# A change to a kernel

A Trainium2 kernel in raw Bass. Each change is traced through the code before it is run; then its result is given, and at the end why.

## The inputs

From the reference program:

~~~python
kernel_name = 'mk_gnn_resnorm_d2_gnn_r32_3a46ba'
~~~

The reference program's inputs, by name, type and shape:

~~~text
x: float32 [50000, 160]
src: int32 [25000]
dst: int32 [25000]
edge_attr_16: float32 [25000, 16]
edge_attr_4: float32 [25000, 4]
edge_attr_64: float32 [25000, 64]
node_vec1: float32 [50000, 1]
L0_gnn_lin1_ws: float32 [64, 64]
L0_gnn_lin1_wv: float32 [32, 32]
L0_gnn_fc_w1: float32 [64, 64]
L0_gnn_fc_w2: float32 [64, 224]
L0_gnn_sc_ws: float32 [64, 96]
L0_gnn_sc_wv: float32 [32, 32]
L0_gnn_lin2_ws: float32 [96, 96]
L0_gnn_lin2_wv: float32 [128, 32]
L1_gnn_Wfc1: float32 [16, 64]
L1_gnn_Wfc2: float32 [64, 192]
L1_gnn_Wsc0: float32 [64, 64]
L1_gnn_Wsc1: float32 [32, 32]
L1_gnn_Wl1_0: float32 [64, 64]
L1_gnn_Wl1_1: float32 [32, 32]
L1_gnn_Wl2_s: float32 [96, 64]
L1_gnn_Wl2_v: float32 [96, 32]
L1_gnn_Wa: float32 [96, 1]
~~~

## The kernel

This version passes the check below. Parts that the changes do not touch are left out, as marked.

~~~python
import math
import numpy as np
import concourse.bass as bass
from concourse import mybir
from contextlib import ExitStack
F32 = mybir.dt.float32
I32 = mybir.dt.int32
ALU = mybir.AluOpType
ACT = mybir.ActivationFunctionType
P = 128
N, E = 50000, 25000
S, V = 64, 32
D = S + 3 * V
M = S + 2 * V
PAIR = 2 * P
NP = -(-E // PAIR)
T = 4
GROUP = T * P
NG = -(-N // GROUP)
N_PAD = NG * GROUP
ROWS = N_PAD + PAIR
H = 64
EPS = 1e-5
WARM = [6, 6]
LAYERS = [
# ... lines 26 to 28 left out
def wait_count(eng, sem, n):
    if not isinstance(n, int) or n > 0:
        eng.wait_ge(sem, n)
def run_stages(eng, base, count, depth, stages):
    assert (count - depth) % 4 == 0
    for k in range(base, base + depth):
        for lag, f in stages:
            if k - lag >= base:
                f(k - lag, k - lag - base, (k - lag) % 4)
    with eng.Fori(base + depth, base + count - 3, 4) as i:
        for r in range(4):
            for lag, f in stages:
                f(i + (r - lag), i + (r - lag - base), (base + depth + r - lag) % 4)
    for k in range(base + count, base + count + depth):
        for lag, f in stages:
            if k - lag < base + count:
                f(k - lag, k - lag - base, (k - lag) % 4)
def landed(j, turn, ring, per=16):
    return (j - turn) * (per // ring) + per
def stored(n, turn):
    return 16 * len(range(turn, n, 4))
def program(nc, A, out):
    ctx = ExitStack()
    with ctx:
        def sb(name, shape, dt=F32):
            return ctx.enter_context(nc.sbuf_tensor(name, shape, dt))
        def two(name, shape, dt=F32):
            return [sb(f"{name}{u}", shape, dt) for u in range(2)] * 2
        def four(name, shape, dt=F32):
            return [sb(f"{name}{u}", shape, dt) for u in range(4)]
        def sem(name):
            return ctx.enter_context(nc.semaphore(name))
        def sem2(name):
            return [sem(f"{name}{u}") for u in range(2)] * 2
        def sem4(name):
            return [sem(f"{name}{u}") for u in range(4)]
        def dram(name, shape):
            return nc.dram_tensor(name, shape, F32, kind="Internal").ap()
        x1_rows = dram("x1_rows", (N_PAD, D))
        table = [dram(f"table{l}", (ROWS, LAYERS[l]["ROW"])) for l in range(2)]
        ident = sb("ident", [P, P])
# ... lines 70 to 79 left out
        earlier = sb("earlier", [P, PAIR])
        spare_row = sb("spare_row", [P, NP, 2])
        spare_i = sb("spare_i", [P, NP, 2], I32)
        minus_half = sb("minus_half", [P, T])
        quarter = sb("quarter", [P, T])
        dst_all = sb("dst_all", [P, NP * 2], I32)
        attr_all = sb("attr_all", [P, NP * 2, 6])
        ea_all = sb("ea_all", [P, NP * 2, 6])
# ... lines 88 to 111 left out
        is_later = two("is_later", [P, 2])
        step = two("step", [P, 2])
        junk = sb("junk", [P, 3 * P])
        xT = four("xT", [M, GROUP])
        zT = four("zT", [T * V, P])
        x1g = four("x1g", [P, T, D])
        x1z = two("x1z", [P, T, V])
        tab = four("tab", [P, T, 192])
        gate = two("gate", [P, T, 96])
        res = four("res", [P, T, D])
        stats = two("stats", [P, T, 6])
        mean2, apart, squares, apart2, var_in, var_e, neg_mean = [
            sb(n, [P, T]) for n in ("mean2", "apart", "squares", "apart2", "var_in", "var_e", "neg_mean")]
        rstd = four("rstd", [P, T])
        shift = four("shift", [P, T])
        y = four("y", [P, T, D])
        small = two("small", [P, T, 4])
        W1 = LAYERS[1]["ROW"]
        tab1 = [t_[:, :, :].rearrange("p t c -> p (t c)")[:, 0:T * W1].rearrange("p (t c) -> p t c", c=W1) for t_ in tab]
        ps = ctx.enter_context(nc.psum_tensor("ps", [P, 8 * 512], F32))
        def bank(b, n=512):
            return ps[:, b * 512:b * 512 + n]
        xgT_ps = bank(0, 384).rearrange("p (k e) -> p k e", k=3)
# ... lines 135 to 137 left out
        midT_ps = bank(4, 768).rearrange("p (k e) -> p k e", k=6)
        o_ps = [bank(6, 2 * (L["SO"] + 128)).rearrange("p (t c) -> p t c", t=2) for L in LAYERS]
        sum_ps = [bank(7, 2 * L["ROW"]).rearrange("p (t c) -> p t c", t=2) for L in LAYERS]
        n0_ps = [ps[:, u * 1024:(u + 1) * 1024].rearrange("p (b c) -> p b c", b=2)[:, :, 0:384]
                 .rearrange("p b (t c) -> p b t c", t=2) for u in range(2)]
        x0_ps = [bank(4 + 2 * u).rearrange("p (t c) -> p t c", t=T) for u in range(2)]
        z0_ps = [bank(5 + 2 * u, T * V).rearrange("p (t c) -> p t c", t=T) for u in range(2)]
        x1T_ps = [bank(2 * u) for u in range(2)]
        z1T_ps = [bank(2 * u + 1, P) for u in range(2)]
        n1_ps = [ps[:, (2 + u) * 1024:(3 + u) * 1024].rearrange("p (b c) -> p b c", b=2)[:, :, 0:2 * D]
                 .rearrange("p b (t c) -> p b t c", t=2) for u in range(2)]
        n0_ps, x0_ps, z0_ps, x1T_ps, z1T_ps, n1_ps = [b * 2 for b in (n0_ps, x0_ps, z0_ps, x1T_ps, z1T_ps, n1_ps)]
        s_w = sem("weights_loaded")
        s_all = sem("edge_arrays_loaded")
        s_fill = sem("weights_cleared")
# ... lines 153 to 193 left out
        s_nxT = sem4("turned_x_loaded")
        s_nx = sem4("node_inputs_loaded")
        s_z1 = sem("self_connection_added")
        s_nT = sem("nodes_turned")
        s_nTsb = sem("nodes_turned_copied")
        s_np = sem("self_connection_done")
        s_xb = sem("x_turned_back")
        s_added = sem("table_row_added")
        s_scgate = sem("gates_scaled")
        s_gate = sem("gates_ready")
        s_f = sem("gated_ready")
        s_res = sem("residual_ready")
        s_bn = sem("stats_ready")
        s_p1, s_p2, s_p3, s_p4 = [sem(f"variance_step{n}") for n in range(4)]
        s_rstd = sem("rstd_ready")
        s_shift = sem("shift_ready")
        s_y = sem("y_ready")
        s_store = sem4("y_stored")
        s_q1 = sem("count_step1")
        s_q2 = sem("count_step2")
        s_q3 = sem("count_step3")
# ... lines 215 to 217 left out
        for l, (w1, w2, l1s, l1v, scs, scv) in enumerate([
                ("L0_gnn_fc_w1", "L0_gnn_fc_w2", "L0_gnn_lin1_ws", "L0_gnn_lin1_wv", "L0_gnn_sc_ws", "L0_gnn_sc_wv"),
                ("L1_gnn_Wfc1", "L1_gnn_Wfc2", "L1_gnn_Wl1_0", "L1_gnn_Wl1_1", "L1_gnn_Wsc0", "L1_gnn_Wsc1")]):
            R = LAYERS[l]["R"]
# ... lines 222 to 224 left out
            SG = LAYERS[l]["SG"]
# ... lines 226 to 243 left out
        for l, w in ((0, wv), (1, wv1)):
            SO = LAYERS[l]["SO"]
# ... lines 246 to 258 left out
        for l in range(2):
            SG = LAYERS[l]["SG"]
# ... lines 261 to 267 left out
        def _(sp):
            sp.dma_start(dst_all[:, :], A["dst_col"]).then_inc(s_all, 16)
            sp.dma_start(attr_all[:, :, :].rearrange("p a b -> p (a b)"), A["attr6"]).then_inc(s_all, 16)
            sp.dma_start(a_all[:, :, :].rearrange("p g t -> p (g t)"), A["a_node"]).then_inc(s_all, 16)
            sp.wait_ge(s_fill, 1)
            for dst, src in loads:
                sp.dma_start(dst, src).then_inc(s_w, 16)
            for l in range(2):
                base = l * NP
                def load_src(j, m, u):
                    wait_count(sp, s_gather[u], landed(j - 4, u, 4, 32))
                    sp.dma_start(src_i[u][:, :], A["src_col"][bass.ds(m, 1)].rearrange("a p t -> p (a t)")).then_inc(s_src[u], 16)
                def load_attr(j, m, u):
                    wait_count(sp, s_hid, j - 3)
                    R2 = 2 * LAYERS[l]["R"]
                    sp.dma_start(attrT[u][0:R2, :], A[f"attrT{l}"][bass.ds(m, 1)].rearrange("a k e -> k (a e)")).then_inc(s_attr[u], 16)
                def load_dst_row(j, m, u):
                    wait_count(sp, s_same, j - 3)
                    sp.dma_start(dst_row[u][:, :], A["dst_row"][bass.ds(m, 1), :].partition_broadcast(P)).then_inc(s_drow[u], 16)
                def clear_table1(j, m, u):
                    sp.dma_start(table[1][bass.ds(m * GROUP, GROUP), :].rearrange("(p t) c -> p (t c)", t=T),
                                 zeros[:, 0:T * LAYERS[1]["ROW"]]).then_inc(s_zero[1], 16)
                assert NP == NG
                run_stages(sp, base, NP, 10, [(0, load_src), (0, load_attr), (4, load_dst_row)] + [(4, clear_table1)] * (l == 0))
                W = LAYERS[l]["ROW"]
                def load_turned(g, m, u):
                    wait_count(sp, s_xb, g - 3)
                    sp.dma_start(xT[u][:, :], A["xT"][bass.ds(m, 1)].rearrange("a k n -> k (a n)")).then_inc(s_nxT[u], 16)
                    sp.dma_start(zT[u][:, :], A["zT"][bass.ds(m, 1)].rearrange("a k n -> k (a n)")).then_inc(s_nxT[u], 16)
                def load_x1(g, m, u):
                    wait_count(sp, s_z1, g - 3 - NG)
                    sp.sem_inc(s_sptick, 1)
                    sp.dma_start(x1g[u][:, :, :].rearrange("p t c -> p (t c)"),
                                 x1_rows[bass.ds(m * GROUP, GROUP), :].rearrange("(p t) c -> p (t c)", t=T)).then_inc(s_nxT[u], 32)
                def load_table(g, m, u):
                    if isinstance(m, int) and m == 0:
                        for v in range(2):
                            sp.wait_ge(s_scat[v], (l + 1) * NP * 16)
                    wait_count(sp, s_res, g - 3)
                    sp.sem_inc(s_sptick, 1)
                    sp.dma_start(tab[u][:, :, :].rearrange("p t c -> p (t c)")[:, 0:T * W],
                                 table[l][bass.ds(m * GROUP, GROUP), :].rearrange("(p t) c -> p (t c)", t=T)).then_inc(s_nx[u], 16)
                if l == 0:
                    run_stages(sp, 0, NG, 10, [(0, load_turned), (2, load_table)])
                    sp.dma_start(table[1][N_PAD:ROWS, :].rearrange("(p t) c -> p (t c)", p=P),
                                 zeros[:, 0:2 * LAYERS[1]["ROW"]]).then_inc(s_zero[1], 16)
                else:
                    for u in range(4):
                        sp.wait_ge(s_store[u], stored(NG, u))
                    run_stages(sp, NG, NG, 10, [(0, load_x1), (2, load_table)])
            for u in range(4):
                sp.wait_ge(s_store[u], stored(2 * NG, u))
        @block.gpsimd
        def _(pool):
            nc.gpsimd.memset(ident[:, :], 0.0)
            nc.gpsimd.memset(earlier[:, :], 1.0)
            nc.gpsimd.memset(minus_half[:, :], -0.5)
            nc.gpsimd.memset(quarter[:, :], 0.25)
            nc.gpsimd.iota(spare_i[:, :, :], pattern=[[0, NP], [P, 2]], base=N_PAD, channel_multiplier=1).then_inc(s_step, 1)
            pool.wait_ge(s_step, 1)
            nc.gpsimd.affine_select(out=ident[:, :], in_=ident[:, :], compare_op=ALU.not_equal, fill=1.0,
                                    base=0, pattern=[[-1, P]], channel_multiplier=1)
# ... lines 330 to 332 left out
            for l in range(2):
                rows, width = (A["x_rows"], D + 1) if l == 0 else (x1_rows, D)
                def gather(j, m, u):
                    wait_count(pool, s_xgT, j - 3)
                    if l == 0:
                        wait_count(pool, s_ea, j - 3)
                    pool.wait_ge(s_src[u], landed(j, u, 4))
                    pool.sem_inc(s_ptick, 1)
                    for t in range(2):
                        pool.indirect_dma_start(
                            out=xg[u][:, t, 0:width], out_offset=None, in_=rows,
                            in_offset=bass.IndirectOffsetOnAxis(ap=src_i[u][:, t:t + 1], axis=0)).then_inc(s_gather[u], 16)
                def scatter(j, m, u):
                    wait_count(pool, s_sumsb, j + 1)
                    wait_count(pool, s_row, j + 1)
                    wait_count(pool, s_scat[(u + 1) % 2], landed(j - 1, (u + 1) % 2, 2, 32))
                    if isinstance(j, int) and j == l * NP:
                        pool.wait_ge(s_zero[l], 16 * (25 if l == 0 else NG + 1))
                    pool.sem_inc(s_ptick, 1)
                    W = LAYERS[l]["ROW"]
                    for t in range(2):
                        pool.indirect_dma_start(
                            out=table[l], out_offset=bass.IndirectOffsetOnAxis(ap=row_i[u][:, t:t + 1], axis=0),
                            in_=sums[u][:, t, 0:W], in_offset=None, compute_op=ALU.add).then_inc(s_scat[u], 16)
                if l == 1:
                    for u in range(4):
                        pool.wait_ge(s_store[u], stored(NG, u))
                run_stages(pool, l * NP, NP, 10, [(0, gather), (7, scatter)])
                def powers(g, m, u):
                    st = stats[u]
                    tt, ts = nc.gpsimd.tensor_tensor, nc.gpsimd.tensor_scalar
                    pool.wait_ge(s_bn, g + 1)
                    wait_count(pool, s_y, g - 3)
                    tt(mean2[:, :], st[:, :, 1], st[:, :, 4], ALU.add)
                    tt(apart[:, :], st[:, :, 1], st[:, :, 4], ALU.subtract)
                    tt(squares[:, :], st[:, :, 2], st[:, :, 5], ALU.add).then_inc(s_p1, 1)
                    pool.wait_ge(s_p1, g + 1)
                    tt(apart2[:, :], apart[:, :], apart[:, :], ALU.mult)
                    ts(neg_mean[:, :], mean2[:, :], -0.5, None, ALU.mult)
                    ts(var_in[:, :], squares[:, :], 1.0 / D, EPS, ALU.mult, ALU.add).then_inc(s_p2, 1)
                    pool.wait_ge(s_p2, g + 1)
                    tt(apart2[:, :], apart2[:, :], quarter[:, :], ALU.mult).then_inc(s_p3, 1)
                    pool.wait_ge(s_p3, g + 1)
                    tt(var_e[:, :], var_in[:, :], apart2[:, :], ALU.add).then_inc(s_p4, 1)
                    pool.wait_ge(s_p4, g + 1)
                    tt(rstd[u][:, :], var_e[:, :], minus_half[:, :], ALU.pow).then_inc(s_rstd, 1)
                    pool.wait_ge(s_rstd, g + 1)
                    tt(shift[u][:, :], neg_mean[:, :], rstd[u][:, :], ALU.mult).then_inc(s_shift, 1)
                def factor(g, m, u):
                    tt = nc.gpsimd.tensor_tensor
                    tb, q = tab1[u], small[u]
                    pool.wait_ge(s_q2, g + 1 - NG)
                    a_of = a_all[:, bass.ds(m, 1), :].rearrange("p g t -> p (g t)")
                    tt(q[:, :, 1], a_of, q[:, :, 1], ALU.mult).then_inc(s_q3, 1)
                    pool.wait_ge(s_q3, g + 1 - NG)
                    tt(q[:, :, 2], q[:, :, 1], tb[:, :, 0], ALU.mult).then_inc(s_q4, 1)
                    pool.wait_ge(s_q4, g + 1 - NG)
                    tt(q[:, :, 3], q[:, :, 2], q[:, :, 1], ALU.mult).then_inc(s_q5, 1)
                def scale_gates(g, m, u):
                    pool.wait_ge(s_gate, g + 1)
                    a = a_all[:, bass.ds(m, 1), :].rearrange("p g t -> p (g t)").unsqueeze(2).to_broadcast([P, T, 96])
                    nc.gpsimd.tensor_tensor(gate[u][:, :, :], gate[u][:, :, :], a, ALU.mult).then_inc(s_scgate, 1)
                if l == 0:
                    run_stages(pool, 0, NG, 10, [(0, scale_gates), (3, powers)])
                else:
                    run_stages(pool, NG, NG, 6, [(0, factor), (1, powers)])
        @block.tensor
        def _(pe):
            mm, turn = nc.tensor.matmul, nc.tensor.transpose
            pe.wait_ge(s_scaled, 1)
            pe.wait_ge(s_pconst, 1)
            for l in range(2):
                L = LAYERS[l]
                SO, R2 = L["SO"], 2 * L["R"]
                def turn_x(j, m, u):
                    pe.wait_ge(s_gather[u], landed(j, u, 4, 32))
                    pe.wait_ge(s_xz, j + 1)
                    wait_count(pe, s_xgTsb, j)
                    for t in range(2):
                        turn(xgT_ps[:, t, :], xg[u][:, t, 0:M], ident[:, :])
                    turn(xgT_ps[0:2 * V, 2, :], xz[u][:, :, :], ident[:, :]).then_inc(s_xgT, 1)
                def hidden(j, m, u):
                    pe.wait_ge(s_attr[u], landed(j, u, 4))
                    wait_count(pe, s_hidsb, j)
                    mm(hidT_ps, fc1[l][0:R2, :], attrT[u][0:R2, :], start=True, stop=True).then_inc(s_hid, 1)
                def first_map(j, m, u):
                    pe.wait_ge(s_xgTsb, j + 1)
                    wait_count(pe, s_hs, j)
                    pe.wait_ge(s_hidsb, j + 1)
                    for t in range(2):
                        mm(h_ps[:, t, 0:M], xgT[u][:, t, :], lin1_m[l][:, :], start=True, stop=True)
                    mm(h_ps[:, :, M:D], xgT[u][0:2 * V, 2, :], lin1_z[l][:, :], start=True, stop=True).then_inc(s_h, 1)
                def edge_weights(j, m, u):
                    wait_count(pe, s_mid, j)
                    for t in range(2):
                        q = slice(t * H, (t + 1) * H)
                        last = mm(w_ps[l][:, t, :], hidT[u][q, :], fc2[l][q, :], start=True, stop=True)
                    last.then_inc(s_wd, 1)
                def turn_mid(j, m, u):
                    pe.wait_ge(s_mid, j + 1)
                    wait_count(pe, s_midTsb, j)
                    for c in range(2):
                        for t in range(2):
                            last = turn(midT_ps[:, 2 * c + t, :], mid[u][:, t, c * P:(c + 1) * P], ident[:, :])
                    if L["cross"]:
                        for t in range(2):
                            last = turn(midT_ps[0:96, 4 + t, :], mid[u][:, t, 256:352], ident[:, :])
                    last.then_inc(s_midT, 1)
# ... lines 441 to 453 left out
                def sum_pair(j, m, u):
                    pe.wait_ge(s_ms, j + 1)
                    pe.wait_ge(s_mv, j + 1)
                    pe.wait_ge(s_same, j + 1)
                    wait_count(pe, s_sumsb, j)
                    mm(sum_ps[l][:, 0, :], same0[u][:, :], msg[l][u][:, 0, :], start=True, stop=False)
                    mm(sum_ps[l][:, 0, :], same1[u][:, 0:P], msg[l][u][:, 1, :], start=False, stop=True)
                    mm(sum_ps[l][:, 1, :], same1[u][:, P:PAIR], msg[l][u][:, 1, :], start=True, stop=True).then_inc(s_sum, 1)
                if l == 1:
                    pe.wait_ge(s_res, NG)
                run_stages(pe, l * NP, NP, 10, [(1, first_map), (0, hidden), (1, edge_weights), (0, turn_x),
                                                (3, second_map), (2, turn_mid), (5, sum_pair)])
                def self_connection(o, z, u, w_m, w_z):
                    for t in range(T):
                        mm(o[:, t // 2, t % 2, 0:z], xT[u][:, t * P:(t + 1) * P], w_m[:, :], start=True, stop=True)
                    for b in range(2):
                        last = mm(o[:, b, :, z:z + V], zT[u][:, :], w_z[:, b * 2 * V:(b + 1) * 2 * V], start=True, stop=True)
                    last.then_inc(s_np, 1)
                def nodes0(g, m, u):
                    pe.wait_ge(s_nxT[u], landed(g, u, 4, 32))
                    wait_count(pe, s_added, g - 1)
                    self_connection(n0_ps[u], 160, u, self_m[0], self_z[0])
                def turn_back(g, m, u):
                    wait_count(pe, s_res, g - 1)
                    for t in range(T):
                        turn(x0_ps[u][:, t, :], xT[u][:, t * P:(t + 1) * P], ident[:, :])
                    turn(z0_ps[u].rearrange("p t c -> p (t c)"), zT[u][:, :], ident[:, :]).then_inc(s_xb, 1)
                def turn1(g, m, u):
                    pe.wait_ge(s_nxT[u], landed(g, u, 4, 32))
                    pe.wait_ge(s_xz, g + 1 + 2 * NP - NG)
                    wait_count(pe, s_nTsb, g - 1 - NG)
                    for t in range(T):
                        turn(x1T_ps[u][:, t * P:(t + 1) * P], x1g[u][:, t, 0:M], ident[:, :])
                    turn(z1T_ps[u], x1z[u][:, :, :], ident[:, :]).then_inc(s_nT, 1)
                def nodes1(g, m, u):
                    pe.wait_ge(s_nTsb, g + 1 - NG)
                    wait_count(pe, s_z1, g - 1 - NG)
                    self_connection(n1_ps[u], M, u, self_m[1], self_z[1])
                pe.wait_ge(s_sumsb, (l + 1) * NP)
                for _ in range(WARM[l]):
                    mm(ps[:, 0:512], ident[:, :], zeros[:, 0:512], start=True, stop=True)
                if l == 0:
                    run_stages(pe, 0, NG, 6, [(0, nodes0), (1, turn_back)])
                else:
                    run_stages(pe, NG, NG, 6, [(0, turn1), (1, nodes1)])
        @block.scalar
        def _(act):
# ... lines 501 to 507 left out
            for l in range(2):
                L = LAYERS[l]
                SO, W = L["SO"], L["ROW"]
                def copy_h(j, m, u):
                    act.wait_ge(s_h, j + 1)
                    if not (isinstance(j, int) and j == (l + 1) * NP - 1):
                        act.wait_ge(s_hid, j + 2)
                    wait_count(act, s_mid, j - 1)
                    copy(hs[u][:, :, 0:D], h_ps[:, :, :])
                    copy(hs[u][:, :, D:D + 2 * V], h_ps[:, :, S:S + 2 * V]).then_inc(s_hs, 1)
                def hidden_act(j, m, u):
                    act.wait_ge(s_hid, j + 1)
                    wait_count(act, s_wd, j - 1)
                    nc.scalar.activation(hidT[u][:, :], hidT_ps, ACT.Silu).then_inc(s_hidsb, 1)
                def copy_z(j, m, u):
                    act.wait_ge(s_gather[u], landed(j, u, 4, 32))
                    wait_count(act, s_xgT, j - 1)
                    copy(xz[u][:, :, :], xg[u][:, :, M:D]).then_inc(s_xz, 1)
                def copy_xT(j, m, u):
                    act.wait_ge(s_xgT, j + 1)
                    wait_count(act, s_h, j - 1)
                    copy(xgT[u][:, 0:2, :], xgT_ps[:, 0:2, :])
                    copy(xgT[u][0:2 * V, 2, :], xgT_ps[0:2 * V, 2, :]).then_inc(s_xgTsb, 1)
                def copy_message(j, m, u):
                    act.wait_ge(s_o, j + 1)
                    wait_count(act, s_sum, j - 1)
                    copy(msg[l][u][:, :, 0:SO], o_ps[l][:, :, 0:SO]).then_inc(s_ms, 1)
                def copy_midT(j, m, u):
                    act.wait_ge(s_midT, j + 1)
                    wait_count(act, s_o, j - 1)
                    last = copy(midT[u][:, 0:4, :], midT_ps[:, 0:4, :])
                    if L["cross"]:
                        last = copy(midT[u][0:96, 4:6, :], midT_ps[0:96, 4:6, :])
                    last.then_inc(s_midTsb, 1)
                def copy_sums(j, m, u):
                    act.wait_ge(s_sum, j + 1)
                    wait_count(act, s_scat[u], landed(j - 2, u % 2, 2, 32))
                    copy(sums[u][:, :, 0:W], sum_ps[l][:, :, :]).then_inc(s_sumsb, 1)
                run_stages(act, l * NP, NP, 10, [(0, copy_z), (1, copy_h), (0, hidden_act), (0, copy_xT),
                                                 (3, copy_message), (2, copy_midT), (5, copy_sums)])
                def gates(g, m, u):
                    act.wait_ge(s_added, g + 1)
                    wait_count(act, s_f, g - 1)
                    for t in range(T):
                        a = a_all[:, bass.ds(m, 1), t:t + 1].rearrange("p g t -> p (g t)")
                        last = nc.scalar.activation(gate[u][:, t, :], tab[u][:, t, 0:96], ACT.Sigmoid, scale=a)
                    last.then_inc(s_gate, 1)
                def copy_z1(g, m, u):
                    act.wait_ge(s_nxT[u], landed(g, u, 4, 32))
                    wait_count(act, s_nT, g - 1 - NG)
                    copy(x1z[u][:, :, :], x1g[u][:, :, M:D]).then_inc(s_xz, 1)
                def copy_nT(g, m, u):
                    act.wait_ge(s_nT, g + 1 - NG)
                    wait_count(act, s_np, g - 1)
                    copy(xT[u][:, :], x1T_ps[u])
                    copy(zT[u][:, :], z1T_ps[u]).then_inc(s_nTsb, 1)
                def normalise(g, m, u):
                    act.wait_ge(s_shift, g + 1)
                    wait_count(act, s_store[u], landed(g - 4, u, 4))
                    for t in range(T):
                        last = nc.scalar.activation(y[u][:, t, :], res[u][:, t, :], ACT.Identity,
                                                    scale=rstd[u][:, t:t + 1], bias=shift[u][:, t:t + 1])
                    last.then_inc(s_y, 1)
                def store(g, m, u):
                    act.wait_ge(s_y, g + 1)
                    act.sem_inc(s_atick, 1)
                    to = x1_rows if l == 0 else out
                    act.dma_start(to[bass.ds(m * GROUP, GROUP), :].rearrange("(p t) c -> p (t c)", t=T),
                                  y[u][:, :, :].rearrange("p t c -> p (t c)")).then_inc(s_store[u], 16)
                run_stages(act, l * NG, NG, 10, ([(0, gates)] if l == 0 else [(0, copy_z1), (1, copy_nT)]) + [(5, store), (4, normalise)])
        @block.vector
        def _(dve):
# ... lines 580 to 596 left out
            def planes(ap):
                return ap.rearrange("p t (i c) -> p t i c", c=V)
            for l in range(2):
                L = LAYERS[l]
                SO = L["SO"]
                def scale_attr(j, m, u):
                    dve.wait_ge(s_gather[u], landed(j, u, 4, 32))
                    at = bass.ds(m * 2, 2)
                    a = xg[u][:, :, D:D + 1].to_broadcast([P, 2, 6])
                    tt(ea_all[:, at, :], attr_all[:, at, :], a, ALU.mult).then_inc(s_ea, 1)
# ... lines 607 to 613 left out
                    def comp(k):
                        return ea_all[:, bass.ds(m * 2, 2), k:k + 3].unsqueeze(3).to_broadcast([P, 2, 3, V])
                    def e0(t):
                        return ea_all[:, bass.ds(m * 2 + t, 1), 0:1].rearrange("p a b -> p (a b)")
# ... lines 618 to 642 left out
                def message_vectors(j, m, u):
                    dve.wait_ge(s_ms, j + 1)
                    wait_count(dve, s_sum, j - 1)
                    e1 = ea_all[:, bass.ds(m * 2, 2), 1:4].unsqueeze(3).to_broadcast([P, 2, 3, V])
                    p32 = o_ps[l][:, :, SO + 3 * V:SO + 4 * V].unsqueeze(2).to_broadcast([P, 2, 3, V])
                    tt(planes(pe1[u][:, :, :]), p32, e1, ALU.mult).then_inc(s_pe1, 1)
                def message_sum(j, m, u):
                    dve.wait_ge(s_pe1, j + 1)
                    tt(msg[l][u][:, :, SO:SO + 3 * V], pe1[u][:, :, :], o_ps[l][:, :, SO:SO + 3 * V], ALU.add).then_inc(s_mv, 1)
                def compare(j, m, u):
                    dve.wait_ge(s_drow[u], landed(j, u, 4))
                    wait_count(dve, s_sum, j - 1)
                    def dst(t):
                        return dst_f[:, bass.ds(m * 2 + t, 1)]
                    nc.vector.tensor_scalar(same0[u][:, :], dst_row[u][:, 0:P], dst(0), None, ALU.is_equal)
                    nc.vector.tensor_scalar(same1[u][:, :], dst_row[u][:, :], dst(1), None, ALU.is_equal).then_inc(s_same, 1)
                def mark_later(j, m, u):
                    dve.wait_ge(s_same, j + 1)
                    dve.sem_inc(s_dtick, 1)
                    ttr = nc.vector.tensor_tensor_reduce
                    ttr(out=junk[:, 0:P], in0=same0[u][:, :], in1=earlier[:, P:PAIR], scale=1.0, scalar=0.0,
                        op0=ALU.mult, op1=ALU.max, accum_out=is_later[u][:, 0:1])
                    ttr(out=junk[:, P:], in0=same1[u][:, :], in1=earlier[:, :], scale=1.0, scalar=0.0,
                        op0=ALU.mult, op1=ALU.max, accum_out=is_later[u][:, 1:2]).then_inc(s_later, 1)
                def step_rows(j, m, u):
                    dve.wait_ge(s_later, j + 1)
                    tt(step[u][:, :], is_later[u][:, :], to_spare[:, bass.ds(m * 2, 2)], ALU.mult).then_inc(s_stepd, 1)
                def choose_rows(j, m, u):
                    wait_count(dve, s_scat[u], landed(j - 2, u % 2, 2, 32))
                    at = bass.ds(m * 2, 2)
                    if l == 0:
                        dve.wait_ge(s_stepd, j + 1)
                        tt(row_i[u][:, :], step[u][:, :], dst_f[:, at], ALU.add)
                        tt(row_all[:, at], step[u][:, :], dst_f[:, at], ALU.add).then_inc(s_row, 1)
                    else:
                        nc.vector.tensor_copy(row_i[u][:, :], row_all[:, at]).then_inc(s_row, 1)
# ... lines 679 to 682 left out
                else:
                    run_stages(dve, NP, NP, 10, [
                        (4, message_vectors), (4, compare), (4, message_sum), (1, products), (5, choose_rows)])
                def add_table(g, m, u):
                    dve.wait_ge(s_np, g + 1)
                    dve.wait_ge(s_nx[u], landed(g, u, 4))
                    t4 = tab[u][:, :, :].rearrange("p (b t) c -> p b t c", b=2)
                    tt(t4, n0_ps[u], t4, ALU.add).then_inc(s_added, 1)
                def gated0(g, m, u):
                    dve.wait_ge(s_scgate, g + 1)
                    wait_count(dve, s_y, g - 3)
                    tt(res[u][:, :, 0:S], tab[u][:, :, 0:S], gate[u][:, :, 0:S], ALU.mult)
                    tt(planes(res[u][:, :, S:D]), planes(tab[u][:, :, 96:192]),
                       gate[u][:, :, S:96].unsqueeze(2).to_broadcast([P, T, 3, V]), ALU.mult).then_inc(s_f, 1)
                def residual0(g, m, u):
                    dve.wait_ge(s_f, g + 1)
                    dve.wait_ge(s_xb, g + 1)
                    tt(res[u][:, :, 0:M], res[u][:, :, 0:M], x0_ps[u], ALU.add)
                    tt(res[u][:, :, M:D], res[u][:, :, M:D], z0_ps[u], ALU.add).then_inc(s_res, 1)
                def residual1(g, m, u):
                    tb, q = tab1[u], small[u]
                    dve.wait_ge(s_nx[u], landed(g, u, 4))
                    wait_count(dve, s_res, g - 1)
                    nc.vector.tensor_scalar(q[:, :, 0], tb[:, :, 161], 1.0, None, ALU.max).then_inc(s_q1, 1)
                    dve.wait_ge(s_np, g + 1)
                    wait_count(dve, s_y, g - 3)
                    def self_connection(t):
                        a = a_all[:, bass.ds(m, 1), t:t + 1].rearrange("p g t -> p (g t)")
                        return stt(res[u][:, t, :], n1_ps[u][:, t // 2, t % 2, :], a, x1g[u][:, t, :], ALU.mult, ALU.add)
                    self_connection(0)
                    dve.wait_ge(s_q1, g + 1 - NG)
                    nc.vector.reciprocal(q[:, :, 1], q[:, :, 0]).then_inc(s_q2, 1)
                    for t in range(1, T):
                        last = self_connection(t)
                    last.then_inc(s_z1, 1)
                def table_row1(g, m, u):
                    dve.wait_ge(s_z1, g + 1 - NG)
                    dve.wait_ge(s_q5, g + 1 - NG)
                    for t in range(T):
                        last = stt(res[u][:, t, :], tab1[u][:, t, 1:161], small[u][:, t, 3:4], res[u][:, t, :], ALU.mult, ALU.add)
                    last.then_inc(s_res, 1)
                def stats_of(g, m, u):
                    dve.wait_ge(s_res, g + 1)
                    wait_count(dve, s_shift, g - 1)
                    for t in range(T):
                        last = nc.vector.bn_stats(stats[u][:, t, :], res[u][:, t, :])
                    last.then_inc(s_bn, 1)
                if l == 0:
                    run_stages(dve, 0, NG, 6, [(2, gated0), (0, add_table), (2, residual0), (3, stats_of)])
                else:
                    run_stages(dve, NG, NG, 6, [(0, residual1), (1, stats_of), (0, table_row1)])
_WEIGHTS = [
# ... lines 735 to 737 left out
def kernel(**inputs):
# ... lines 739 to 745 left out
    turned = padded.reshape(NG, P, T, D).transpose(0, 3, 2, 1).reshape(NG, D, GROUP)
    a_node = np.zeros(N_PAD, a.dtype)
    a_node[:N] = a[:, 0]
    def edges(v, fill=0):
        p = np.full((NP * PAIR,) + v.shape[1:], fill, v.dtype)
        p[:E] = v
        return p.reshape((NP, 2, P) + v.shape[1:])
    src, dst = edges(g["src"]), edges(g["dst"], N)
    attr = edges(g["edge_attr_4"])[..., [0, 1, 2, 3, 1, 2]]
    arrays = {
        "x_rows": np.concatenate([planar, a], 1),
        "xT": turned[:, :M], "zT": turned[:, M:].reshape(NG, V, T, P).transpose(0, 2, 1, 3).reshape(NG, T * V, P),
        "a_node": a_node.reshape(NG, P, T).transpose(1, 0, 2).reshape(P, NG * T),
        "src_col": src.transpose(0, 2, 1),
        "dst_col": dst.transpose(2, 0, 1).reshape(P, NP * 2),
# ... lines 761 to 768 left out
    aps = {k[3:]: nc.dram_tensor(k, v.shape, mybir.dt.from_np(v.dtype), kind="ExternalInput").ap()
           for k, v in arrays.items()}
    out = nc.dram_tensor("out_rows", (N_PAD, D), F32, kind="ExternalOutput").ap()
# ... lines 772 to 776 left out
~~~

## The check

Each version is built for the chip and then run in the instruction-level simulator with its race detector on. The run must end, and the outputs must be finite and agree with the reference within bounds. A version can fail by a data race, a semaphore race, a deadlock, NaN or inf, wrong values, a read of memory that it has not written, or a refusal by the build. The simulator fills memory that was never written with NaN and refuses most reads of bytes that still belong to an earlier tile. The race detector takes semaphore waits and drains, with what follows from them, as order. Queue order serves between TensorE's matmuls and transposes, except in the row-tile case below; on another engine it does not order a compute instruction's write after an earlier compute instruction's read, whatever the distance. It also counts as data races, when nothing orders them, two engines on one PSUM bank and 32-partition quadrant, reads included; two matmuls from different row tiles of one tiling mode into one bank and quadrant; and two Pool instructions in which different Q7 cores both read or both write the same 16 partitions, the cores being counted from each operand's start partition. A wait on an engine's compute instruction covers its earlier compute instructions. Most reads of SBUF or PSUM bytes last written under another tensor's name are refused, padding included.

## Change 1, to the kernel above

~~~diff
--- before.py
+++ after.py
@@ -80,8 +80,7 @@
         earlier = sb("earlier", [P, PAIR])
         spare_row = sb("spare_row", [P, NP, 2])
         spare_i = sb("spare_i", [P, NP, 2], I32)
-        minus_half = sb("minus_half", [P, T])
-        quarter = sb("quarter", [P, T])
+        minus_half = sb("minus_half", [P, 2 * T])
         dst_all = sb("dst_all", [P, NP * 2], I32)
         attr_all = sb("attr_all", [P, NP * 2, 6])
         ea_all = sb("ea_all", [P, NP * 2, 6])
@@ -112,18 +111,22 @@
         is_later = two("is_later", [P, 2])
         step = two("step", [P, 2])
         junk = sb("junk", [P, 3 * P])
-        xT = four("xT", [M, GROUP])
-        zT = four("zT", [T * V, P])
+        xzT = four("xzT", [P, GROUP + P])
+        xT = [w[0:M, 0:GROUP] for w in xzT]
+        zT = [w[0:T * V, GROUP:GROUP + P] for w in xzT]
         x1g = four("x1g", [P, T, D])
         x1z = two("x1z", [P, T, V])
         tab = four("tab", [P, T, 192])
         gate = two("gate", [P, T, 96])
         res = four("res", [P, T, D])
-        stats = two("stats", [P, T, 6])
-        mean2, apart, squares, apart2, var_in, var_e, neg_mean = [
-            sb(n, [P, T]) for n in ("mean2", "apart", "squares", "apart2", "var_in", "var_e", "neg_mean")]
-        rstd = four("rstd", [P, T])
-        shift = four("shift", [P, T])
+        stats2 = [sb(f"stats{h}", [P, 2, T, 6]) for h in range(2)]
+        stats = [stats2[u // 2][:, u % 2, :, :] for u in range(4)]
+        mean2, apart, squares, apart2, var_in, var4, neg_mean2, half_rstd = [
+            sb(n, [P, 2 * T]) for n in ("mean2", "apart", "squares", "apart2", "var_in", "var4", "neg_mean2", "half_rstd")]
+        rstd2 = [sb(f"rstd{h}", [P, 2 * T]) for h in range(2)]
+        shift2 = [sb(f"shift{h}", [P, 2 * T]) for h in range(2)]
+        rstd = [rstd2[u // 2][:, u % 2 * T:(u % 2 + 1) * T] for u in range(4)]
+        shift = [shift2[u // 2][:, u % 2 * T:(u % 2 + 1) * T] for u in range(4)]
         y = four("y", [P, T, D])
         small = two("small", [P, T, 4])
         W1 = LAYERS[1]["ROW"]
@@ -138,15 +141,13 @@
         midT_ps = bank(4, 768).rearrange("p (k e) -> p k e", k=6)
         o_ps = [bank(6, 2 * (L["SO"] + 128)).rearrange("p (t c) -> p t c", t=2) for L in LAYERS]
         sum_ps = [bank(7, 2 * L["ROW"]).rearrange("p (t c) -> p t c", t=2) for L in LAYERS]
-        n0_ps = [ps[:, u * 1024:(u + 1) * 1024].rearrange("p (b c) -> p b c", b=2)[:, :, 0:384]
-                 .rearrange("p b (t c) -> p b t c", t=2) for u in range(2)]
-        x0_ps = [bank(4 + 2 * u).rearrange("p (t c) -> p t c", t=T) for u in range(2)]
-        z0_ps = [bank(5 + 2 * u, T * V).rearrange("p (t c) -> p t c", t=T) for u in range(2)]
-        x1T_ps = [bank(2 * u) for u in range(2)]
-        z1T_ps = [bank(2 * u + 1, P) for u in range(2)]
-        n1_ps = [ps[:, (2 + u) * 1024:(3 + u) * 1024].rearrange("p (b c) -> p b c", b=2)[:, :, 0:2 * D]
-                 .rearrange("p b (t c) -> p b t c", t=2) for u in range(2)]
-        n0_ps, x0_ps, z0_ps, x1T_ps, z1T_ps, n1_ps = [b * 2 for b in (n0_ps, x0_ps, z0_ps, x1T_ps, z1T_ps, n1_ps)]
+        def rows_of(b, n):
+            return ps[:, b * 512:(b + 2) * 512].rearrange("p (t c) -> p t c", t=T)[:, :, 0:n]
+        n0_ps = [rows_of(2 * u, 192) for u in range(2)] * 2
+        x0_ps = [rows_of(4 + 2 * u, D) for u in range(2)] * 2
+        x1T_ps = [bank(2 * u) for u in range(2)] * 2
+        z1T_ps = [bank(2 * u + 1, P) for u in range(2)] * 2
+        n1_ps = [rows_of(4 + 2 * u, D) for u in range(2)] * 2
         s_w = sem("weights_loaded")
         s_all = sem("edge_arrays_loaded")
         s_fill = sem("weights_cleared")
@@ -198,16 +199,16 @@
         s_nTsb = sem("nodes_turned_copied")
         s_np = sem("self_connection_done")
         s_xb = sem("x_turned_back")
-        s_added = sem("table_row_added")
         s_scgate = sem("gates_scaled")
         s_gate = sem("gates_ready")
         s_f = sem("gated_ready")
         s_res = sem("residual_ready")
         s_bn = sem("stats_ready")
-        s_p1, s_p2, s_p3, s_p4 = [sem(f"variance_step{n}") for n in range(4)]
+        s_p1, s_p2, s_p3 = [sem(f"variance_step{n}") for n in range(3)]
         s_rstd = sem("rstd_ready")
         s_shift = sem("shift_ready")
         s_y = sem("y_ready")
+        s_y3 = sem("last_tile_of_y_ready")
         s_store = sem4("y_stored")
         s_q1 = sem("count_step1")
         s_q2 = sem("count_step2")
@@ -292,8 +293,7 @@
                 W = LAYERS[l]["ROW"]
                 def load_turned(g, m, u):
                     wait_count(sp, s_xb, g - 3)
-                    sp.dma_start(xT[u][:, :], A["xT"][bass.ds(m, 1)].rearrange("a k n -> k (a n)")).then_inc(s_nxT[u], 16)
-                    sp.dma_start(zT[u][:, :], A["zT"][bass.ds(m, 1)].rearrange("a k n -> k (a n)")).then_inc(s_nxT[u], 16)
+                    sp.dma_start(xzT[u][:, :], A["xzT"][bass.ds(m, 1)].rearrange("a k n -> k (a n)")).then_inc(s_nxT[u], 32)
                 def load_x1(g, m, u):
                     wait_count(sp, s_z1, g - 3 - NG)
                     sp.sem_inc(s_sptick, 1)
@@ -303,7 +303,7 @@
                     if isinstance(m, int) and m == 0:
                         for v in range(2):
                             sp.wait_ge(s_scat[v], (l + 1) * NP * 16)
-                    wait_count(sp, s_res, g - 3)
+                    wait_count(sp, s_res if l else s_np, g - 3)
                     sp.sem_inc(s_sptick, 1)
                     sp.dma_start(tab[u][:, :, :].rearrange("p t c -> p (t c)")[:, 0:T * W],
                                  table[l][bass.ds(m * GROUP, GROUP), :].rearrange("(p t) c -> p (t c)", t=T)).then_inc(s_nx[u], 16)
@@ -322,7 +322,6 @@
             nc.gpsimd.memset(ident[:, :], 0.0)
             nc.gpsimd.memset(earlier[:, :], 1.0)
             nc.gpsimd.memset(minus_half[:, :], -0.5)
-            nc.gpsimd.memset(quarter[:, :], 0.25)
             nc.gpsimd.iota(spare_i[:, :, :], pattern=[[0, NP], [P, 2]], base=N_PAD, channel_multiplier=1).then_inc(s_step, 1)
             pool.wait_ge(s_step, 1)
             nc.gpsimd.affine_select(out=ident[:, :], in_=ident[:, :], compare_op=ALU.not_equal, fill=1.0,
@@ -359,25 +358,32 @@
                         pool.wait_ge(s_store[u], stored(NG, u))
                 run_stages(pool, l * NP, NP, 10, [(0, gather), (7, scatter)])
                 def powers(g, m, u):
-                    st = stats[u]
+                    if u % 2 == 0:
+                        return
+                    h = u // 2
+                    st = stats2[h][:, :, :, :].rearrange("p g t s -> p (g t) s")
                     tt, ts = nc.gpsimd.tensor_tensor, nc.gpsimd.tensor_scalar
                     pool.wait_ge(s_bn, g + 1)
                     wait_count(pool, s_y, g - 3)
-                    tt(mean2[:, :], st[:, :, 1], st[:, :, 4], ALU.add)
                     tt(apart[:, :], st[:, :, 1], st[:, :, 4], ALU.subtract)
-                    tt(squares[:, :], st[:, :, 2], st[:, :, 5], ALU.add).then_inc(s_p1, 1)
+                    tt(squares[:, :], st[:, :, 2], st[:, :, 5], ALU.add)
+                    tt(mean2[:, :], st[:, :, 1], st[:, :, 4], ALU.add).then_inc(s_p1, 2)
                     pool.wait_ge(s_p1, g + 1)
                     tt(apart2[:, :], apart[:, :], apart[:, :], ALU.mult)
-                    ts(neg_mean[:, :], mean2[:, :], -0.5, None, ALU.mult)
-                    ts(var_in[:, :], squares[:, :], 1.0 / D, EPS, ALU.mult, ALU.add).then_inc(s_p2, 1)
+                    ts(var_in[:, :], squares[:, :], 4.0 / D, 4.0 * EPS, ALU.mult, ALU.add).then_inc(s_p2, 2)
+                    ts(neg_mean2[:, :], mean2[:, :], -1.0, None, ALU.mult)
                     pool.wait_ge(s_p2, g + 1)
-                    tt(apart2[:, :], apart2[:, :], quarter[:, :], ALU.mult).then_inc(s_p3, 1)
+                    tt(var4[:, :], var_in[:, :], apart2[:, :], ALU.add).then_inc(s_p3, 2)
                     pool.wait_ge(s_p3, g + 1)
-                    tt(var_e[:, :], var_in[:, :], apart2[:, :], ALU.add).then_inc(s_p4, 1)
-                    pool.wait_ge(s_p4, g + 1)
-                    tt(rstd[u][:, :], var_e[:, :], minus_half[:, :], ALU.pow).then_inc(s_rstd, 1)
+                    tt(half_rstd[:, :], var4[:, :], minus_half[:, :], ALU.pow).then_inc(s_rstd, 2)
                     pool.wait_ge(s_rstd, g + 1)
-                    tt(shift[u][:, :], neg_mean[:, :], rstd[u][:, :], ALU.mult).then_inc(s_shift, 1)
+                    ts(rstd2[h][:, :], half_rstd[:, :], 2.0, None, ALU.mult)
+                    tt(shift2[h][:, :], neg_mean2[:, :], half_rstd[:, :], ALU.mult).then_inc(s_shift, 2)
+                def normalise_last(g, m, u):
+                    pool.wait_ge(s_shift, g + 1)
+                    wait_count(pool, s_store[u], landed(g - 4, u, 4))
+                    nc.gpsimd.tensor_scalar(y[u][:, T - 1, :], res[u][:, T - 1, :], rstd[u][:, T - 1:T], shift[u][:, T - 1:T],
+                                            ALU.mult, ALU.add).then_inc(s_y3, 1)
                 def factor(g, m, u):
                     tt = nc.gpsimd.tensor_tensor
                     tb, q = tab1[u], small[u]
@@ -393,9 +399,9 @@
                     a = a_all[:, bass.ds(m, 1), :].rearrange("p g t -> p (g t)").unsqueeze(2).to_broadcast([P, T, 96])
                     nc.gpsimd.tensor_tensor(gate[u][:, :, :], gate[u][:, :, :], a, ALU.mult).then_inc(s_scgate, 1)
                 if l == 0:
-                    run_stages(pool, 0, NG, 10, [(0, scale_gates), (3, powers)])
+                    run_stages(pool, 0, NG, 10, [(0, scale_gates), (4, normalise_last), (3, powers)])
                 else:
-                    run_stages(pool, NG, NG, 6, [(0, factor), (1, powers)])
+                    run_stages(pool, NG, NG, 6, [(0, factor), (2, normalise_last), (1, powers)])
         @block.tensor
         def _(pe):
             mm, turn = nc.tensor.matmul, nc.tensor.transpose
@@ -463,21 +469,28 @@
                     pe.wait_ge(s_res, NG)
                 run_stages(pe, l * NP, NP, 10, [(1, first_map), (0, hidden), (1, edge_weights), (0, turn_x),
                                                 (3, second_map), (2, turn_mid), (5, sum_pair)])
-                def self_connection(o, z, u, w_m, w_z):
-                    for t in range(T):
-                        mm(o[:, t // 2, t % 2, 0:z], xT[u][:, t * P:(t + 1) * P], w_m[:, :], start=True, stop=True)
-                    for b in range(2):
-                        last = mm(o[:, b, :, z:z + V], zT[u][:, :], w_z[:, b * 2 * V:(b + 1) * 2 * V], start=True, stop=True)
-                    last.then_inc(s_np, 1)
                 def nodes0(g, m, u):
                     pe.wait_ge(s_nxT[u], landed(g, u, 4, 32))
-                    wait_count(pe, s_added, g - 1)
-                    self_connection(n0_ps[u], 160, u, self_m[0], self_z[0])
+                    wait_count(pe, s_f, g - 1)
+                    o = n0_ps[u]
+                    for t in range(T):
+                        mm(o[:, t, 0:160], xT[u][:, t * P:(t + 1) * P], self_m[0][:, :], start=t % 2 == 0, stop=False,
+                           skip_group_check=True)
+                    for b in range(2):
+                        mm(o[:, 2 * b:2 * b + 2, 160:192], zT[u][:, :], self_z[0][:, b * 2 * V:(b + 1) * 2 * V],
+                           start=False, stop=False, skip_group_check=True)
+                    pe.wait_ge(s_nx[u], landed(g, u, 4))
+                    for t in range(T):
+                        last = mm(o[:, t, :], ident[:, :], tab[u][:, t, :], start=False, stop=True, skip_group_check=True)
+                    last.then_inc(s_np, 1)
                 def turn_back(g, m, u):
                     wait_count(pe, s_res, g - 1)
                     for t in range(T):
-                        turn(x0_ps[u][:, t, :], xT[u][:, t * P:(t + 1) * P], ident[:, :])
-                    turn(z0_ps[u].rearrange("p t c -> p (t c)"), zT[u][:, :], ident[:, :]).then_inc(s_xb, 1)
+                        turn(x0_ps[u][:, t, 0:M], xT[u][:, t * P:(t + 1) * P], ident[:, :])
+                    for b in range(2):
+                        q = slice(b * 2 * V, (b + 1) * 2 * V)
+                        last = turn(x0_ps[u][:, 2 * b:2 * b + 2, M:D], zT[u][q, :], ident[q, q])
+                    last.then_inc(s_xb, 1)
                 def turn1(g, m, u):
                     pe.wait_ge(s_nxT[u], landed(g, u, 4, 32))
                     pe.wait_ge(s_xz, g + 1 + 2 * NP - NG)
@@ -488,12 +501,18 @@
                 def nodes1(g, m, u):
                     pe.wait_ge(s_nTsb, g + 1 - NG)
                     wait_count(pe, s_z1, g - 1 - NG)
-                    self_connection(n1_ps[u], M, u, self_m[1], self_z[1])
+                    o = n1_ps[u]
+                    for t in range(T):
+                        mm(o[:, t, 0:M], xT[u][:, t * P:(t + 1) * P], self_m[1][:, :], start=True, stop=True)
+                    for b in range(2):
+                        last = mm(o[:, 2 * b:2 * b + 2, M:D], zT[u][:, :], self_z[1][:, b * 2 * V:(b + 1) * 2 * V],
+                                  start=True, stop=True)
+                    last.then_inc(s_np, 1)
                 pe.wait_ge(s_sumsb, (l + 1) * NP)
                 for _ in range(WARM[l]):
                     mm(ps[:, 0:512], ident[:, :], zeros[:, 0:512], start=True, stop=True)
                 if l == 0:
-                    run_stages(pe, 0, NG, 6, [(0, nodes0), (1, turn_back)])
+                    run_stages(pe, 0, NG, 6, [(1, turn_back), (0, nodes0)])
                 else:
                     run_stages(pe, NG, NG, 6, [(0, turn1), (1, nodes1)])
         @block.scalar
@@ -546,11 +565,11 @@
                 run_stages(act, l * NP, NP, 10, [(0, copy_z), (1, copy_h), (0, hidden_act), (0, copy_xT),
                                                  (3, copy_message), (2, copy_midT), (5, copy_sums)])
                 def gates(g, m, u):
-                    act.wait_ge(s_added, g + 1)
+                    act.wait_ge(s_np, g + 1)
                     wait_count(act, s_f, g - 1)
                     for t in range(T):
                         a = a_all[:, bass.ds(m, 1), t:t + 1].rearrange("p g t -> p (g t)")
-                        last = nc.scalar.activation(gate[u][:, t, :], tab[u][:, t, 0:96], ACT.Sigmoid, scale=a)
+                        last = nc.scalar.activation(gate[u][:, t, :], n0_ps[u][:, t, 0:96], ACT.Sigmoid, scale=a)
                     last.then_inc(s_gate, 1)
                 def copy_z1(g, m, u):
                     act.wait_ge(s_nxT[u], landed(g, u, 4, 32))
@@ -564,12 +583,13 @@
                 def normalise(g, m, u):
                     act.wait_ge(s_shift, g + 1)
                     wait_count(act, s_store[u], landed(g - 4, u, 4))
-                    for t in range(T):
+                    for t in range(T - 1):
                         last = nc.scalar.activation(y[u][:, t, :], res[u][:, t, :], ACT.Identity,
                                                     scale=rstd[u][:, t:t + 1], bias=shift[u][:, t:t + 1])
                     last.then_inc(s_y, 1)
                 def store(g, m, u):
                     act.wait_ge(s_y, g + 1)
+                    act.wait_ge(s_y3, g + 1)
                     act.sem_inc(s_atick, 1)
                     to = x1_rows if l == 0 else out
                     act.dma_start(to[bass.ds(m * GROUP, GROUP), :].rearrange("(p t) c -> p (t c)", t=T),
@@ -683,22 +703,17 @@
                 else:
                     run_stages(dve, NP, NP, 10, [
                         (4, message_vectors), (4, compare), (4, message_sum), (1, products), (5, choose_rows)])
-                def add_table(g, m, u):
-                    dve.wait_ge(s_np, g + 1)
-                    dve.wait_ge(s_nx[u], landed(g, u, 4))
-                    t4 = tab[u][:, :, :].rearrange("p (b t) c -> p b t c", b=2)
-                    tt(t4, n0_ps[u], t4, ALU.add).then_inc(s_added, 1)
                 def gated0(g, m, u):
                     dve.wait_ge(s_scgate, g + 1)
                     wait_count(dve, s_y, g - 3)
-                    tt(res[u][:, :, 0:S], tab[u][:, :, 0:S], gate[u][:, :, 0:S], ALU.mult)
-                    tt(planes(res[u][:, :, S:D]), planes(tab[u][:, :, 96:192]),
+                    wait_count(dve, s_y3, g - 3)
+                    tt(res[u][:, :, 0:S], n0_ps[u][:, :, 0:S], gate[u][:, :, 0:S], ALU.mult)
+                    tt(planes(res[u][:, :, S:D]), planes(n0_ps[u][:, :, 96:192]),
                        gate[u][:, :, S:96].unsqueeze(2).to_broadcast([P, T, 3, V]), ALU.mult).then_inc(s_f, 1)
                 def residual0(g, m, u):
                     dve.wait_ge(s_f, g + 1)
                     dve.wait_ge(s_xb, g + 1)
-                    tt(res[u][:, :, 0:M], res[u][:, :, 0:M], x0_ps[u], ALU.add)
-                    tt(res[u][:, :, M:D], res[u][:, :, M:D], z0_ps[u], ALU.add).then_inc(s_res, 1)
+                    tt(res[u][:, :, :], res[u][:, :, :], x0_ps[u], ALU.add).then_inc(s_res, 1)
                 def residual1(g, m, u):
                     tb, q = tab1[u], small[u]
                     dve.wait_ge(s_nx[u], landed(g, u, 4))
@@ -706,9 +721,10 @@
                     nc.vector.tensor_scalar(q[:, :, 0], tb[:, :, 161], 1.0, None, ALU.max).then_inc(s_q1, 1)
                     dve.wait_ge(s_np, g + 1)
                     wait_count(dve, s_y, g - 3)
+                    wait_count(dve, s_y3, g - 3)
                     def self_connection(t):
                         a = a_all[:, bass.ds(m, 1), t:t + 1].rearrange("p g t -> p (g t)")
-                        return stt(res[u][:, t, :], n1_ps[u][:, t // 2, t % 2, :], a, x1g[u][:, t, :], ALU.mult, ALU.add)
+                        return stt(res[u][:, t, :], n1_ps[u][:, t, :], a, x1g[u][:, t, :], ALU.mult, ALU.add)
                     self_connection(0)
                     dve.wait_ge(s_q1, g + 1 - NG)
                     nc.vector.reciprocal(q[:, :, 1], q[:, :, 0]).then_inc(s_q2, 1)
@@ -723,12 +739,12 @@
                     last.then_inc(s_res, 1)
                 def stats_of(g, m, u):
                     dve.wait_ge(s_res, g + 1)
-                    wait_count(dve, s_shift, g - 1)
+                    wait_count(dve, s_shift, g - 2 - u % 2)
                     for t in range(T):
                         last = nc.vector.bn_stats(stats[u][:, t, :], res[u][:, t, :])
                     last.then_inc(s_bn, 1)
                 if l == 0:
-                    run_stages(dve, 0, NG, 6, [(2, gated0), (0, add_table), (2, residual0), (3, stats_of)])
+                    run_stages(dve, 0, NG, 6, [(1, gated0), (2, stats_of), (1, residual0)])
                 else:
                     run_stages(dve, NG, NG, 6, [(0, residual1), (1, stats_of), (0, table_row1)])
 _WEIGHTS = [
@@ -754,7 +770,7 @@
     attr = edges(g["edge_attr_4"])[..., [0, 1, 2, 3, 1, 2]]
     arrays = {
         "x_rows": np.concatenate([planar, a], 1),
-        "xT": turned[:, :M], "zT": turned[:, M:].reshape(NG, V, T, P).transpose(0, 2, 1, 3).reshape(NG, T * V, P),
+        "xzT": np.concatenate([turned[:, :M], turned[:, M:].reshape(NG, V, T, P).transpose(0, 2, 1, 3).reshape(NG, T * V, P)], 2),
         "a_node": a_node.reshape(NG, P, T).transpose(1, 0, 2).reshape(P, NG * T),
         "src_col": src.transpose(0, 2, 1),
         "dst_col": dst.transpose(2, 0, 1).reshape(P, NP * 2),
~~~

### Trace

1. The diff in order.
- Scratch: `quarter` is removed, and `minus_half` becomes [128, 8].
- `xT`/`zT` become views of `xzT` [128, 640], four slots.
- `stats`, `rstd` and `shift` become halves of pair tiles `stats2`, `rstd2`, `shift2`. The scratch tiles become 8 wide, with `var4`, `neg_mean2` and `half_rstd` new.
- PSUM: `rows_of` gives four 256-column rows over two banks. `n0_ps` uses banks 0-3, and `x0_ps` and `n1_ps` use banks 4-7.
- Semaphores: `s_added` and `s_p4` go, `s_y3` is added.
- SP: one `xzT` load adds 32 to `s_nxT`, and `load_table` waits on `s_np` in layer 0.
- Pool: `powers` runs only for odd `u` and increments by 2. `normalise_last` is new, placed before `powers` in both stage lists.
- PE: `nodes0` adds the table through `ident`, `turn_back` writes all of `x0_ps`, `nodes1` is rewritten, and the layer 0 stage order changes.
- ACT: `gates` reads `n0_ps`, `normalise` does three tiles, `store` also waits for `s_y3`.
- DVE: `add_table` is gone, `gated0` reads PSUM, `residual0` is one op, the `stats_of` wait changes, and so do the lags.
- Host: `xzT` is concatenated along the last axis.

2. Load and layout. `turned[:, :M]` is [98, 128, 512] and the z part is [98, 128, 128], so `xzT` is [98, 128, 640]. It matches the tile, whose columns 0..511 are x and 512..639 are z. `landed(g, u, 4, 32)` at g=0 is 32, and one DMA adding 32 meets it. The four slots hold the same 640 columns as before, so space does not grow there.

3. PSUM geometry. Row t starts at column 256t of a two-bank span, so t=0,1 are in one bank and t=2,3 in the next. 192 or 160 columns fit without crossing. In `nodes0`, `start=t % 2 == 0` clears each bank once. The t=1 matmul then finds clear bits and overwrites. The z matmul writes columns 160..191 with clear bits, and the `ident` matmul adds the table over bits now set, 192 columns all covered. The sum is right.

4. Does `turn_back` put different row tiles into one bank? The b=0 transpose takes partitions 0..63 into rows 0,1 (first bank), and b=1 takes 64..127 into rows 2,3 (second bank). `ident[q, q]` starts on the same partitions as `zT[q, :]`. The two half-array transposes use different banks, so no conflict comes from them.

5. Who touches `n0_ps[u]` together? PE waits `s_f >= g-1`, so gated0(g-2) is done, which followed `s_scgate` and hence ACT's gates(g-2). DVE reads after `s_scgate >= g+1`, itself after `s_gate`. The three engines are chained on each pair of banks. For `x0_ps`, `turn_back` waits `s_res >= g-1`, and residual0(g) waits `s_xb >= g+1`. Those close as well.

6. Removed waits: `add_table` had waited on `s_np` and `s_nx[u]`. The table wait is now `pe.wait_ge(s_nx[u], landed(g, u, 4))` before the `ident` matmuls. `load_table(g)` overwrites `tab[u]` after `s_np >= g-3`, which means nodes0(g-4) is done, the last reader of that slot.

7. Statistics slots. NG is 98, an even number, so the pairs are (0,1)...(96,97) and (98,99)...(194,195); 98 % 4 is 2, giving u=2,3. stats_of(4) waits `s_shift >= 2`, which powers(1) supplies. stats_of(5) waits `5-2-1 = 2`. stats_of(2) waits 0 and is skipped. Reuse of `stats2[h]` is therefore protected.

8. `rstd2[h]` reuse: powers(5) rewrites what normalise_last(0) and (1) read. It waits `s_bn >= 6`. bn(5) follows gated0(5), which waited `s_y3 >= 2`. This orders the write after the Pool reads, provided the stages get that far.

9. Does the Pool queue itself make progress? The layer 0 list is `[(0, scale_gates), (4, normalise_last), (3, powers)]`, and `run_stages` calls the functions in list order within each k:
- k=0,1,2: scale_gates(0), (1), (2).
- k=3: scale_gates(3); powers(0) has u=0 and returns at `if u % 2 == 0`, so nothing is emitted.
- k=4: scale_gates(4), then normalise_last(0), then powers(1).

normalise_last(0) begins with `pool.wait_ge(s_shift, g + 1)`, that is `s_shift >= 1`. Only the last line of `powers`, `.then_inc(s_shift, 2)`, raises that semaphore among the printed lines. The first emitted `powers` is powers(1), which sits later in the same Pool queue.

10. Could another engine supply the increment? DVE's `stats_of` and ACT's `normalise` only wait on `s_shift`. The semaphore is named "shift_ready" and its other uses are waits. Pool is a single in-order instruction stream, so a blocked wait holds back powers(1). The value stays 0.

11. Does Pool really arrive there? scale_gates(4) needs `s_gate >= 5`. ACT at k=4 issues gates(4) before normalise(0), and needs `s_np >= 5` and `s_f >= 3`. PE's nodes0(4) needs `s_f >= 3`, that is gated0(2), issued by DVE at k=3. gated0(2) needs `s_scgate >= 3`, already given at Pool k=2. stats_of(1) and residual0(2) at k=3 have no wait on `s_shift` or `s_y` above 0. SP's load_table(4) needs `s_np >= 1`. So Pool gets through scale_gates(4) and stops at the wait. ACT stops at normalise(0) with `s_shift >= 1`, and DVE and PE soon run dry behind them.

12. The same count at a middle trip: normalise_last(g) for even g is issued at k=g+4, just ahead of powers(g+1), which alone raises `s_shift` from g to g+2, while the wait asks for g+1. In layer 1, normalise_last(98) at k=100 asks 99 and precedes powers(99) at k=100. Every even group has the fault; with the old per-group `powers` at lag 3, the increment would have come one trip earlier.

13. Remaining places. In `powers`, 4*squares/D + apart² + 4*eps raised to -0.5 gives half of rstd. Doubling it, and multiplying by -(sum of means), gives the right scale and shift. The 8-wide `minus_half` is memset whole. `normalise_last` reads SBUF only, legal for Pool. VectorE ops take one PSUM tensor each. No refusal shows in these operands. The parts left out do not bear on the Pool order.

14. Weighing: the one fault found is certain on every schedule. Pool waits at normalise_last(0) for an increment that its own later powers(1) must give. No earlier race or NaN shows in the printed lines. The forecast is that the run stops in layer 0's node phase with Pool and ACT waiting on `s_shift`.

Verdict before the run: it deadlocks (chance of passing: 2 in 100).

### Result

The version deadlocked.

~~~text
DeadlockException: Deadlock detected!
simulate(): machine quiescent with 39 timeline(s) still parked — deadlock:
  core 0 I-1093: parked on SemWait { wait: SyncWait { sync_type: semaphore, id: 180, ant_name: Some("shift_ready"), wait_mode: sem_ge_imm, wait_value: Some(1), wait_reg: None }, receive_overhead_ns: 35 }
  core 0 I-2615: parked on SemWait { wait: SyncWait { sync_type: semaphore, id: 173, ant_name: Some("gated_ready"), wait_mode: sem_ge_reg, wait_value: None, wait_reg: Some("PE_tmp_2612") }, receive_overhead_ns: 29 }
[cut]
~~~

## Trying a fix

Steps 9 and 12 found this: I-1093, parked on `shift_ready` at 1, fits `normalise_last(0)` ahead of `powers(1)`; `gated_ready`, on a PE register, is downstream. The message is cut. Both layers' lists need `powers` first; moving it keeps pairing and lags.

~~~diff
--- before.py
+++ after.py
@@ -400,7 +400,7 @@
                     nc.gpsimd.tensor_tensor(gate[u][:, :, :], gate[u][:, :, :], a, ALU.mult).then_inc(s_scgate, 1)
                 if l == 0:
-                    run_stages(pool, 0, NG, 10, [(0, scale_gates), (4, normalise_last), (3, powers)])
+                    run_stages(pool, 0, NG, 10, [(0, scale_gates), (3, powers), (4, normalise_last)])
                 else:
-                    run_stages(pool, NG, NG, 6, [(0, factor), (2, normalise_last), (1, powers)])
+                    run_stages(pool, NG, NG, 6, [(0, factor), (1, powers), (2, normalise_last)])
         @block.tensor
         def _(pe):
~~~

It should pass. At k=4 `powers(1)` needs `s_bn >= 2`, which DVE gives at k=3, then raises `s_shift` to 2 before `normalise_last(0)` asks for 1; layer 1 repeats this. `powers(5)` still follows both reads of `rstd2[0]` through `s_y3`, `gated0(5)` and `s_bn`. Counts and space are unchanged. The remaining risk is a later fault that the early stop hid, such as in the half-array transposes. Chance of passing: 83 in 100.

The patched version passed the check.

The pass confirms that both Pool lists now run to the end and that no later fault shows in this checker; the patched version was not run on a chip. Neither of the two changed lines was run alone, so the need for the layer 1 one rests on the code. The patch cures the fault, adds no wait, and keeps the pairing and the lags. Raising the lag of `normalise_last` by one in both lists is another place, not run.

## Why change 1 failed

The deciding rule comes from the code: one in-order stream cannot pass its own wait to reach the increment that satisfies it. Before the change, Pool only produced `s_shift` for the normalisation, and the wait stood in ACT's stream; `powers` also ran for every group. The Trainium skill's debugging page counts unsatisfiable semaphore waits among the causes of hangs, so a chip would hang too (not run).

The trace in hindsight. The forecast was right. Step 9 decided it, step 10 excluded another source of the increment, step 11 showed that Pool reaches the wait, and step 12 carried the fault to layer 1. The failing run shows that `s_shift` never reaches 1. The pass settles for the checker the doubts of steps 3 to 8 on banks, accumulation and slot reuse: the lines they rest on are unchanged in the patched version, apart from the stage order. Nothing about the chip follows from it.

To carry over. When one engine's in-order stream holds both a wait on a semaphore and the only producer that can satisfy it, check for every group that enough increments stand ahead of the wait, by lag and by list order within one trip. A producer that is changed to run once per pair is emitted with the second group, so the first group's wait is the one to check.
